# A change to a kernel

A Trainium2 kernel in raw Bass. Each change is traced through the code before it is run; then its result is given, and at the end why.

## The inputs

The reference program's inputs, by name, type and shape:

~~~text
x: float32 [32, 128, 128]
ctx_1024: float32 [32, 128, 128]
mask_1x1xSxS2_ik0: int32 [1, 1, 128, 128]
L0_attn_Wq: float32 [128, 128]
L0_attn_bq: float32 [128]
L0_attn_Wk: float32 [32, 128]
L0_attn_bk: float32 [32]
L0_attn_Wv: float32 [32, 128]
L0_attn_bv: float32 [32]
L0_attn_Wo: float32 [128, 128]
L0_attn_bo: float32 [128]
L0_xattn_w_q: float32 [128, 128]
L0_xattn_b_q: float32 [128]
L0_xattn_w_k: float32 [128, 128]
L0_xattn_b_k: float32 [128]
L0_xattn_w_v: float32 [128, 128]
L0_xattn_b_v: float32 [128]
L0_xattn_w_o: float32 [128, 128]
L0_xattn_b_o: float32 [128]
L0_ffn_sg_w: float32 [256, 128]
L0_ffn_su_w: float32 [256, 128]
L0_ffn_sd_w: float32 [128, 256]
L0_ffn_router_w: float32 [8, 128]
L0_ffn_routing_bias: float32 [8]
L0_ffn_wg: float32 [8, 256, 128]
L0_ffn_wu: float32 [8, 256, 128]
L0_ffn_wd: float32 [8, 128, 256]
L1_attn_Wq: float32 [1024, 128]
L1_attn_Wk: float32 [1024, 128]
L1_attn_Wv: float32 [1024, 128]
L1_attn_Wo: float32 [128, 1024]
L1_attn_rel_bias: float32 [32, 16]
L1_xattn_Wq: float32 [128, 128]
L1_xattn_bq: float32 [128]
L1_xattn_Wk: float32 [128, 128]
L1_xattn_bk: float32 [128]
L1_xattn_Wv: float32 [128, 128]
L1_xattn_bv: float32 [128]
L1_xattn_Wo: float32 [128, 128]
L1_xattn_bo: float32 [128]
L1_ffn_router_w: float32 [128, 8]
L1_ffn_w1: float32 [8, 128, 128]
L1_ffn_w2: float32 [8, 128, 128]
L1_ffn_shared_gate_up: float32 [128, 256]
L1_ffn_shared_down: float32 [128, 128]
L1_ffn_shared_gate_w: float32 [128, 1]
~~~

## The kernel

This version passes the check below. Parts that the changes do not touch are left out, as marked.

~~~python
from contextlib import ExitStack
from dataclasses import dataclass
from typing import Callable
import numpy as np
import concourse.bass as bass
from concourse import mybir
ALU = mybir.AluOpType
ACT = mybir.ActivationFunctionType
AX = mybir.AxisListType
F32 = mybir.dt.float32
F32R = mybir.dt.float32r
BF16 = mybir.dt.bfloat16
I32 = mybir.dt.int32
B, S, D = 32, 128, 128
# ... lines 15 to 18 left out
RING = 4
# ... lines 20 to 29 left out
FA, SA, LA, MA, VA = 5, 4, 3, 3, 3
# ... lines 31 to 35 left out
    def batch(self, mul, add=0):
# ... lines 37 to 39 left out
    def group(self, mul, add=0):
# ... lines 41 to 43 left out
    def turn(self, mul, add=0, ahead=0):
# ... lines 45 to 51 left out
def need(engine, semaphore, value):
    if isinstance(value, int) and value <= 0:
        return
    engine.wait_ge(semaphore, value)
# ... lines 56 to 128 left out
class Prepare:
# ... lines 130 to 160 left out
    def take_hi(self, nc, act, i, early_loaded, late_loaded, hi_made):
# ... lines 162 to 166 left out
        nc.scalar.copy(hi, whole).then_inc(hi_made, 1)
# ... lines 168 to 218 left out
class Opening:
# ... lines 220 to 284 left out
    def keep_table(self, nc, act, ps_rel):
        act.wait_ge(self.rel_made, 1)
        nc.scalar.copy(self.by_rel[:], ps_rel).then_inc(self.rel_ready, 1)
def head_attention(nc, sem, name, x_sb, norm, ident, identb, QK, layers, mask, scale, prepare, opening, make_lead, staging, make_follow, handed):
    with ExitStack() as ctx:
# ... lines 290 to 417 left out
        def sp_program(sp):
# ... lines 419 to 435 left out
            def emit(t):
# ... lines 437 to 459 left out
                to = layer_of(t, FA + 1)
                if kv_src[to] is not None and t.k % 2 == 0 and t.has(-2 * FA, 2 * NG_ALL - 4 - 2 * FA):
# ... lines 462 to 466 left out
                    sp.dma_start(kvT[p][:], kv_src[to][:, bass.ds(t.group(GT, (FA + 1 - to * NG) * GT), GT)]).then_inc(kv_loaded[p], 16)
# ... lines 468 to 652 left out
        def act_program(act):
# ... lines 654 to 662 left out
            def emit(t):
# ... lines 664 to 667 left out
                if nxt:
# ... lines 669 to 671 left out
                    nc.scalar.copy(shiftT[q][:], ps_shiftT).then_inc(shiftT_ready, 1)
                if prev:
                    act.wait_ge(pv_done, t.batch(UNITS, 0))
                    need(act, spread_turned, t.batch(1, -1))
                    nc.scalar.copy(oT_spread[:].rearrange("d u q -> d (u q)"), ps_pv[:, 0:2 * S]).then_inc(spread_ready, 1)
# ... lines 677 to 680 left out
                if front:
# ... lines 682 to 684 left out
                    nc.scalar.copy(xnT[slot(t, FA)][:], ps_xv[:, 0, :]).then_inc(xnT_ready, 1)
# ... lines 686 to 696 left out
                if t.k % 2 == 0 and t.has(-2 * VA, 2 * NG_ALL - 2 - 2 * VA):
# ... lines 698 to 701 left out
                    nc.scalar.copy(v_heads(V[slot(t, VA)])[:, :, :, 0:HD], ps_xv[:, 1, :].rearrange("s (j h d) -> s j h d", j=G, d=HD)).then_inc(v_ready, 1)
# ... lines 703 to 905 left out
def shared_heads(nc, sem, name, x_sb, norm, ident, folded, bias, ctx, bank_scores, bank_pT_v, bank_o, bank_xy, bank_k, bank_q):
# ... lines 907 to 992 left out
    def act_step(t):
        now = t.has(0, B - 1)
        front = t.k % 2 == 0 and t.has(-2 * FG, 2 * NG - 2 - 2 * FG)
        if now:
            act.wait_ge(pT_made, t.batch(1, 1))
            need(act, pv_done, t.batch(1, 0))
            nc.scalar.copy(probsT[:], ps_pT[:]).then_inc(pT_ready, 1)
        if front:
# ... lines 1001 to 1003 left out
            nc.scalar.copy(xnT[par(t, 2 * FG)][:], ps_xy[:, 0:GT]).then_inc(xT_ready, 1)
# ... lines 1005 to 1010 left out
        if front:
            for i, (dst, src) in enumerate(((Q, ps_q), (K, ps_k))):
# ... lines 1013 to 1015 left out
                nc.scalar.copy(dst[par(t, 2 * FG)][:], src[:]).then_inc(qk_ready, 1)
        if t.k % 2 == 1 and t.has(-1, 2 * NG - 3):
            act.wait_ge(v_made, t.group(1, 2))
            need(act, pv_done, t.batch(1, -1))
            nc.scalar.copy(V[par(t, 1)][:], ps_v[:]).then_inc(v_ready, 1)
# ... lines 1021 to 1079 left out
MT = MG * S
# ... lines 1081 to 1088 left out
    def uses(self, mul, add=0):
# ... lines 1090 to 1118 left out
def experts(nc, sem, name, x_sb, norm, ident, QK, w, small, matrices, layer, out, ctx, normed, over):
# ... lines 1120 to 1167 left out
    ps_y = psum("ps_y", [D, 2, MT])
    ps_gate = psum("ps_gate", [128, GATES, MT])
    ps_up = psum("ps_up", [128, UPS, MT])
    ps_xT = ps_y
    ps_cT = (ps_y[:, 1, :] if n_up == C else psum("ps_cT", [128, MT])[:]).rearrange("p (q s) -> p q s", q=4)
# ... lines 1173 to 1220 left out
        for these, semaphore in ((slice(0, HEAD_ROWS), share_head), (slice(HEAD_ROWS, rows), share_loaded[0])):
# ... lines 1222 to 1432 left out
    def act_front(act, t):
# ... lines 1434 to 1436 left out
        if t.has(0, NMG - 1):
# ... lines 1438 to 1440 left out
            nc.scalar.copy(xnT[t.k % 2], ps_xT[:, t.k % 2, :]).then_inc(xnT_ready, 1)
            nc.scalar.copy(xh[:, bass.ds(t.batch(MT), MT)], ps_xT[:, t.k % 2, :]).then_inc(xh_ready, 1)
# ... lines 1443 to 1452 left out
    def keep_combine(act, h):
        act.wait_ge(cT_made, h + 1)
        nc.scalar.copy(combineT[:, half_of(h, 4), :], ps_cT[:, half_of(h, 4), :]).then_inc(cT_ready, 1)
    def act_route(act):
        route_squash(act, 0)
    def act_rest(act):
# ... lines 1459 to 1465 left out
        def take_hi(t, c, group=0):
# ... lines 1467 to 1469 left out
            nc.scalar.copy(hidden_hi[b][:], hidden[b][:]).then_inc(hi_ready, 1)
# ... lines 1471 to 1476 left out
        def emit(t):
            now, prev = t.has(0, NMG - 1), t.has(1, NMG)
            for c in range(C):
# ... lines 1480 to 1485 left out
                if prev and c == EVAC_C + LAG - 1:
                    act.wait_ge(down_done, t.batch(C, 0))
                    need(act, y_turned, t.batch(1, 0))
                    nc.scalar.copy(yT[:], ps_y[:, (t.k - 1) % 2, :]).then_inc(y_copied, 1)
# ... lines 1490 to 1514 left out
    def pe_rest(pe):
# ... lines 1516 to 1533 left out
        def last_product(t, c):
# ... lines 1535 to 1542 left out
            three(ps_y[:, t.k % 2, :], down_hi[:, c, :], down_lo[:, c, :], hidden_hi[b][:], hidden_lo[b][:], c == 0, c == C - 1).then_inc(down_done, 1)
# ... lines 1544 to 1567 left out
                last = nc.tensor.transpose(ps_cT[:, q, :], combine[:, 2 * q:2 * q + 2].rearrange("s g e b -> s (g e b)"), ident[:])
            last.then_inc(cT_made, 1)
        pe.wait_ge(xl_ready, 2)
        for c in range(EARLY):
            first_products(Turn(None, FIRST), c, 1)
        pe.wait_ge(xh_ready, NMG - 1)
        turn_combine(0)
        for c in range(EARLY, LAG):
            first_products(Turn(None, FIRST), c, 1)
        pe_front(pe, Turn(None, NMG - 1))
        pair_steps(pe, emit, FIRST + 1, LOOP_FROM, LOOP_TO, LAST)
    return Follow(sp_start, None, None, sp_rest, None, pool_front, pool_rest, dve_front, dve_logits, dve_choose, dve_combine, dve_rest,
                  act_front, act_route, act_rest, pe_front, pe_rest)
W = S
HALF_B = B // 2
CLEARS = 13
PER_HALF = (HALF_B * S * 2 + EXP * (W - 1)) // W
COUNTS = 16
F = 256
def sparse_experts(nc, sem, name, x_sb, norm, ident, QK, w, small, matrices, ctx, normed, over, blank, ahead):
    def sb(label, shape, dt=F32, stack=ctx):
        return stack.enter_context(nc.sbuf_tensor(f"{name}_{label}", shape, dt))
    def psum(label, shape):
        return ctx.enter_context(nc.psum_tensor(f"{name}_{label}", shape, F32))
    router, router_bias, rank = small
    gate_up_hi, gate_up_lo, down = matrices
    xh, xl = sb("xh", [D, B * S], F32R), sb("xl", [D, B * S], F32R)
    xnT = [sb(f"xnT{p}", [D, MT]) for p in range(2)]
    logits = sb("logits", [S, B, EXP])
    probs = sb("probs", [S, B, EXP])
    hit = sb("hit", [S, B, EXP])
    others = sb("others", [S, B, EXP])
    chosen = sb("chosen", [S, 2, B, EXP])
    total, place, best = sb("total", [S, B]), sb("place", [S, B]), sb("best", [S, 2, B])
    many = sb("many", [S, 2, HALF_B + 1, EXP], BF16)
    tables = sb("tables", [S, COUNTS + EXP * EXP + PER_HALF + S])
    before, ones = sb("before", [S, S], BF16), sb("ones", [S, S], BF16)
    above = tables[:, 0:COUNTS]
    earlier = tables[:, COUNTS:COUNTS + EXP * EXP].rearrange("s (e i) -> s e i", e=EXP)
    starts = tables[:, COUNTS + EXP * EXP:COUNTS + EXP * EXP + PER_HALF]
    spare = [q[:, 0].rearrange("r h t -> r (h t)").bitcast(F32).rearrange("r (p c) -> r p c", p=2) for q in QK]
    xn = [spare[g // 2][:, g % 2].rearrange("s (a d) -> s a d", a=MG) for g in range(NMG)]
    more = sb("more", [S, EXP, COUNTS])
    tiles = sb("tiles", [S, EXP])
    base_of = sb("base_of", [S, EXP, EXP])
    base = sb("base", [S, EXP])
    where = sb("where", [S, HALF_B, EXP])
    slot = sb("slot", [S, 2, HALF_B])
    index = sb("index", [S, 2, B], I32)
    weight = sb("weight", [S, 2, B])
    ended = sb("ended", [S, PER_HALF, EXP])
    tile_of = sb("tile_of", [S, PER_HALF])
    expert_of = sb("expert_of", [S, 2, PER_HALF], I32)
    act_out = [sb(f"act_out{p}", [S, F]) for p in range(3)]
    hidden = [sb(f"hidden{p}", [S, F]) for p in range(3)]
    hT_hi = [sb(f"hT_hi{p}", [128, F], F32R) for p in range(3)]
    hT_lo = [sb(f"hT_lo{p}", [128, F], F32R) for p in range(3)]
    xs = [sb(f"xs{p}", [S, D]) for p in range(RING)]
    rh = [sb(f"rh{p}", [D, W], F32R) for p in range(3)]
    rl = [sb(f"rl{p}", [D, W], F32R) for p in range(3)]
    y_sb = [sb(f"y_sb{p}", [S, D]) for p in range(RING)]
    GATHERS = 8
    gathered = [sb(f"gathered{p}", [S, D]) for p in range(GATHERS)]
    stats, moments, var_eps = sb("stats", [S, B, 6]), sb("moments", [S, B, 2]), sb("var_eps", [S, B])
    xs_dram = [nc.dram_tensor(f"{name}_xs_dram{h}", (PER_HALF * W, D), F32).ap() for h in range(2)]
    y_dram = [nc.dram_tensor(f"{name}_y_dram{h}", (PER_HALF * W, D), F32).ap() for h in range(2)]
    ps_y0 = psum("ps_y0", [S, MT])
    ps_xT = psum("ps_xT", [D, 2, MT])
    ps_gu = psum("ps_gu", [S, 2, 2 * F])
    ps_hT = psum("ps_hT", [128, 2, MT])
    ps_y1 = psum("ps_y1", [S, MT])
    ps_y = [ps_y1, ps_y0]
    ps_logits = ps_y0[:].rearrange("s (b e) -> s b e", e=SLOTS)
    ps_where = [ps_xT[:, h, 0:(HALF_B + 1) * EXP].rearrange("s (b e) -> s b e", e=EXP) for h in range(2)]
    small_loaded, preset, blanked, cleared = sem("small_loaded"), sem("preset"), sem("blanked"), sem("cleared")
    xn_ready, xT_made, xnT_ready, xh_ready, xl_ready = sem("xn_ready"), sem("xT_made"), sem("xnT_ready"), sem("xh_ready"), sem("xl_ready")
    logits_made, route_step, squashed, marked = sem("logits_made"), sem("route_step"), sem("squashed"), sem("marked")
    counted, placed, mapped = sem("counted"), sem("placed"), sem("mapped")
    scattered = [sem.keep(f"scattered{h}") for h in range(2)]
    xs_loaded = [sem(f"xs_loaded{p}") for p in range(RING)]
# ... lines 1648 to 1653 stand in the diff
    SHARED = 32
    ROUTED = 2 * PER_HALF
    UNITS_ALL = B + ROUTED
    TURN_IN, LAG, TURN_H = 5, 3, 1
    FIRST, LAST = -LAG, UNITS_ALL
    SECOND = {"logits": 0, "squash": 1, "find0": 3, "mark0": 4, "find1": 5, "mark1": 6, "count": 7, "place": 8, "map": 10}
    MIX_FROM, MIX_EACH = SHARED + PER_HALF + 6, 2
    MIX_LAST = LAST + 1
    def routed(u):
        return SHARED <= u < SHARED + ROUTED
    def batch_of(u):
        return u if u < SHARED else u - ROUTED
    def unit_of(b):
        return b if b < SHARED else b + ROUTED
    def exists(u):
        return 0 <= u < UNITS_ALL
    def half_of(u):
        return (u - SHARED) // PER_HALF
    def rows_of(dram, u):
        j = (u - SHARED) % PER_HALF
        return dram[half_of(u)][j * W:(j + 1) * W]
    def stored_of(u):
        return (u - SHARED) // RING + 1
    def half(h, n):
        return slice(h * n // 2, (h + 1) * n // 2)
    def sp_start(sp):
        for dst, src in ((router, w["router"]), (router_bias, w["router_bias"]), (rank, w["rank"])):
            sp.dma_start(dst[:], src).then_inc(small_loaded, 16)
    def sp_tables(sp):
        sp.wait_ge(xnT_ready, 2)
        sp.dma_start(tables[:], w["tables"]).then_inc(small_loaded, 16)
    def pool_blank(pool):
        nc.gpsimd.memset(blank, 0.0).then_inc(blanked, 1)
    def sp_clear(sp, i):
        if i == 0:
            sp.wait_ge(blanked, 1)
        n = 6 * B
        for dram in xs_dram:
            to = dram.rearrange("(p r) d -> p (r d)", p=S).rearrange("p (k n) -> p k n", n=n)
            sp.dma_start(to[:, 2 * i:2 * i + 2, :], blank.unsqueeze(1).to_broadcast([S, 2, n])).then_inc(cleared, 16)
    def sp_rest(sp):
        over(sp)
        for u in range(SHARED - 8, UNITS_ALL + 1):
            n = u + 8
            if exists(n) and routed(n):
                sp.wait_ge(scattered[half_of(n)], 16 * 2 * HALF_B)
                need(sp, rT_made, n - SHARED - RING + 1)
                sp.dma_start(xs[n % RING][:], rows_of(xs_dram, n)).then_inc(xs_loaded[n % RING], 16)
            n = u - 1
            if exists(n) and routed(n):
                sp.wait_ge(y_out, n + 1)
                sp.dma_start(rows_of(y_dram, n), y_sb[n % RING][:]).then_inc(y_stored[n % RING], 16)
    def pool_front(pool, t):
        if t.k == -1:
            pool.sem_inc(xl_ready, 1)
        if t.has(0, NMG - 1):
            pool.wait_ge(xh_ready, t.batch(1, 2))
            tokens = bass.ds(t.batch(MT), MT)
            nc.gpsimd.tensor_tensor(xl[:, tokens], xnT[t.k % 2][:], xh[:, tokens].bitcast(F32), ALU.subtract).then_inc(xl_ready, 1)
    def pool_rest(pool):
        over(pool)
        ahead.lead.pool(At(None, ahead.steps()[0]))
        pool.wait_ge(cleared, 32 * CLEARS)
        for h in range(2):
            pool.wait_ge(placed, h + 1)
            pool.wait_ge(xn_ready, NMG // 2 * (h + 1))
            for b in range(h * HALF_B, (h + 1) * HALF_B):
                if b == 2:
                    pool_front(pool, Turn(None, NMG - 1))
                if b > h * HALF_B:
                    pool.wait_ge(scattered[h], 16 * 2 * (b - h * HALF_B))
                for choice in range(2):
                    pool.indirect_dma_start(xs_dram[h], bass.IndirectOffsetOnAxis(index[:, choice, b:b + 1], 0), xn[b // MG][:, b % MG, :], None).then_inc(scattered[h], 16)
        for h in range(2):
            for p in range(RING):
                last = max(u for u in range(SHARED, SHARED + (h + 1) * PER_HALF) if u % RING == p)
                pool.wait_ge(y_stored[p], 16 * stored_of(last))
            for b in range(h * HALF_B, (h + 1) * HALF_B):
                for n in range(2 * b - 2, 2 * b):
                    if n >= 0:
# ... lines 1734 to 1760 left out
        dve.wait_ge(logits_made, 1 + (h + 1) * NMG // 2)
        nc.vector.tensor_tensor(logits[:, these], ps_logits[:, these, 0:EXP], router_bias[:, 0:EXP].unsqueeze(1).to_broadcast([S, HALF_B, EXP]),
                                ALU.add).then_inc(squashed, 1)
    def route_find(dve, h, choice):
        these = half(h, B)
        source, top = (probs, others)[choice][:, these], best[:, choice, these]
        if choice == 0:
            dve.wait_ge(squashed, 2 * h + 2)
        did(nc.vector.tensor_reduce(top, source, AX.X, ALU.max))
        did(nc.vector.tensor_tensor(hit[:, these], source, per_token(top), ALU.is_equal))
        did(nc.vector.tensor_tensor(hit[:, these], hit[:, these], rank[:].unsqueeze(1).to_broadcast([S, HALF_B, EXP]), ALU.mult))
    def route_mark(dve, h, choice):
        these = half(h, B)
        mark = chosen[:, choice, these]
        did(nc.vector.tensor_reduce(place[:, these], hit[:, these], AX.X, ALU.max))
        did(nc.vector.tensor_tensor(mark, hit[:, these], per_token(place[:, these]), ALU.is_equal))
        if choice == 0:
            did(nc.vector.tensor_tensor(others[:, these], probs[:, these], mark, ALU.subtract))
            did(nc.vector.tensor_tensor(others[:, these], others[:, these], mark, ALU.subtract))
    def route_count(dve, h):
        these = half(h, B)
        nc.vector.tensor_tensor(many[:, h, 0:HALF_B, :], chosen[:, 0, these], chosen[:, 1, these], ALU.add).then_inc(marked, 1)
    def route_place(dve, h):
        these = half(h, B)
        dve.wait_ge(counted, h + 1)
        if h == 0:
            dve.wait_ge(cleared, 32 * CLEARS)
        did(nc.vector.tensor_tensor(more[:], ps_where[h][:, HALF_B, :].unsqueeze(2).to_broadcast([S, EXP, COUNTS]),
                                    above.unsqueeze(1).to_broadcast([S, EXP, COUNTS]), ALU.is_gt))
        did(nc.vector.tensor_reduce(tiles[:], more[:], AX.X, ALU.add))
        did(nc.vector.tensor_tensor(base_of[:], tiles[:].unsqueeze(1).to_broadcast([S, EXP, EXP]), earlier, ALU.mult))
        did(nc.vector.tensor_reduce(base[:], base_of[:], AX.X, ALU.add))
        did(nc.vector.tensor_tensor(where[:], ps_where[h][:, 0:HALF_B, :], base[:].unsqueeze(1).to_broadcast([S, HALF_B, EXP]), ALU.add))
        for choice in range(2):
            did(nc.vector.tensor_tensor(hit[:, these], where[:], chosen[:, choice, these], ALU.mult))
            did(nc.vector.tensor_reduce(slot[:, choice], hit[:, these], AX.X, ALU.add))
        nc.vector.tensor_copy(index[:, :, these], slot[:]).then_inc(placed, 1)
    def route_map(dve, h):
        these = half(h, B)
        did(nc.vector.tensor_scalar(tiles[:], tiles[:], float(W), None, ALU.mult))
        did(nc.vector.tensor_tensor(base[:], base[:], tiles[:], ALU.add))
        did(nc.vector.tensor_tensor(ended[:], base[:].unsqueeze(1).to_broadcast([S, PER_HALF, EXP]),
                                    starts.unsqueeze(2).to_broadcast([S, PER_HALF, EXP]), ALU.is_le))
        did(nc.vector.tensor_reduce(tile_of[:], ended[:], AX.X, ALU.add))
        did(nc.vector.tensor_scalar(tile_of[:], tile_of[:], float(EXP - 1), None, ALU.min))
        nc.vector.tensor_scalar(expert_of[:, h, :], tile_of[:], 1.0, None, ALU.add).then_inc(mapped, 1)
        did(nc.vector.tensor_tensor(total[:, these], best[:, 0, these], best[:, 1, these], ALU.add))
        did(nc.vector.reciprocal(total[:, these], total[:, these]))
        did(nc.vector.tensor_tensor(weight[:, :, these], best[:, :, these], total[:, these].unsqueeze(1).to_broadcast([S, 2, HALF_B]), ALU.mult))
    def dve_logits(dve):
        nc.vector.memset(many[:], 0.0).then_inc(preset, 1)
        nc.vector.memset(ones[:], 1.0).then_inc(preset, 1)
        dve.wait_ge(small_loaded, 64)
        nc.vector.tensor_copy(before[:], tables[:, COUNTS + EXP * EXP + PER_HALF:]).then_inc(preset, 1)
        dve.wait_ge(preset, 3)
        route_logits(dve, 0)
    def dve_choose(dve):
        route_find(dve, 0, 0)
        route_mark(dve, 0, 0)
    def dve_combine(dve):
        route_find(dve, 0, 1)
        route_mark(dve, 0, 1)
        route_count(dve, 0)
    def dve_rest(dve):
        over(dve)
        route_place(dve, 0)
        def make_hidden(u):
            dve.wait_ge(act_ready, u + 1)
            need(dve, hT_made, u - 2)
            nc.vector.tensor_tensor(hidden[u % 3][:], act_out[u % 3][:], ps_gu[:, u % 2, F:], ALU.mult).then_inc(hidden_ready, 1)
        def take_lo(u):
            dve.wait_ge(hi_ready, u + 1)
            need(dve, last_done, u - 2)
            nc.vector.tensor_tensor(hT_lo[u % 3][:], ps_hT[:, u % 2, 0:F], hT_hi[u % 3][:].bitcast(F32), ALU.subtract).then_inc(lo_ready, 1)
        def take_x_lo(u):
            n = u - SHARED
            dve.wait_ge(rh_ready, n + 1)
            need(dve, first_done, u - 2)
            nc.vector.tensor_tensor(rl[n % 3][:], ps_xT[:, n % 2, 0:W], rh[n % 3][:].bitcast(F32), ALU.subtract).then_inc(rl_ready, 1)
        def take_out(u):
# ... lines 1841 to 1852 stand in the diff
            for choice in range(2):
                n = 2 * b + choice
                dve.wait_ge(loaded[n % GATHERS], 16 * (n // GATHERS + 1))
                if choice == 1:
                    dve.wait_ge(mixed, n)
                nc.vector.scalar_tensor_tensor(row(x_sb, b), gathered[n % GATHERS][:], weight[:, choice, b:b + 1], row(x_sb, b), ALU.mult, ALU.add).then_inc(mixed, 1)
            dve.wait_ge(mixed, 2 * b + 2)
            nc.vector.bn_stats(stats[:, b, :], row(x_sb, b)).then_inc(stats_taken, 1)
            dve.wait_ge(stats_taken, b + 1)
            nc.vector.bn_aggr(moments[:, b, :], stats[:, b, :]).then_inc(moments_ready, 1)
        for u in range(FIRST, LAST + 1):
            if exists(u - 1):
                take_out(u - 1)
            if exists(u + LAG):
                make_hidden(u + LAG)
            if exists(u + TURN_H):
                take_lo(u + TURN_H)
            if exists(u + TURN_IN) and routed(u + TURN_IN):
                take_x_lo(u + TURN_IN)
            if u == 0:
                route_map(dve, 0)
            if u == SECOND["logits"]:
                route_logits(dve, 1)
            if u == SECOND["find0"]:
                route_find(dve, 1, 0)
            if u == SECOND["mark0"]:
                route_mark(dve, 1, 0)
            if u == SECOND["find1"]:
                route_find(dve, 1, 1)
            if u == SECOND["mark1"]:
                route_mark(dve, 1, 1)
                route_count(dve, 1)
            if u == SECOND["place"]:
                route_place(dve, 1)
            if u == SECOND["map"]:
                route_map(dve, 1)
            if (u - MIX_FROM) % MIX_EACH == 0 and 0 <= u - MIX_FROM < MIX_EACH * HALF_B:
                mix((u - MIX_FROM) // MIX_EACH)
            if 0 <= u - MIX_LAST <= LAST - MIX_LAST:
                mix(HALF_B + u - MIX_LAST)
        dve.wait_ge(rstd_ready, 2)
        left = list(range(HALF_B + LAST - MIX_LAST + 1, B))
        for k in ahead.steps():
            ahead.lead.dve(At(None, k))
            if left:
                mix(left.pop(0))
        for b in left:
            mix(b)
        dve.wait_ge(moments_ready, B)
        dve.wait_ge(rstd_ready, 4)
    def act_front(act, t):
        if t.k == -1:
            act.sem_inc(xnT_ready, 1)
            act.sem_inc(xh_ready, 1)
        if t.has(0, NMG - 1):
            act.wait_ge(xT_made, t.batch(1, 1))
            need(act, logits_made, t.batch(1, 0))
            need(act, xl_ready, t.batch(1, 0))
            nc.scalar.copy(xnT[t.k % 2][:], ps_xT[:, t.k % 2, :]).then_inc(xnT_ready, 1)
            nc.scalar.copy(xh[:, bass.ds(t.batch(MT), MT)], ps_xT[:, t.k % 2, :]).then_inc(xh_ready, 1)
    def route_squash(act, h):
        these = half(h, B)
        act.wait_ge(squashed, 2 * h + 1)
        nc.scalar.activation(probs[:, these], logits[:, these], ACT.Sigmoid).then_inc(squashed, 1)
    def act_route(act):
        route_squash(act, 0)
    def act_rest(act):
        over(act)
        def squash(u):
            act.wait_ge(first_done, u + 1)
            need(act, hidden_ready, u - 2)
            nc.scalar.activation(act_out[u % 3][:], ps_gu[:, u % 2, 0:F], ACT.Silu).then_inc(act_ready, 1)
        def take_hi(u):
            act.wait_ge(hT_made, u + 1)
            need(act, last_done, u - 2)
            nc.scalar.copy(hT_hi[u % 3][:], ps_hT[:, u % 2, 0:F]).then_inc(hi_ready, 1)
        def take_x_hi(u):
            n = u - SHARED
# ... lines 1931 to 1937 stand in the diff
                take_hi(u + TURN_H)
            if exists(u + TURN_IN) and routed(u + TURN_IN):
                take_x_hi(u + TURN_IN)
            if u == FIRST:
                act_front(act, Turn(None, NMG - 1))
            if u == SECOND["squash"]:
                route_squash(act, 1)
        act.wait_ge(hi_ready, UNITS_ALL)
        for k in ahead.steps():
            ahead.lead.act(At(None, k))
    def pe_front(pe, t):
        if t.k == -1:
            pe.wait_ge(small_loaded, 48)
            pe.sem_inc(logits_made, 1)
        if t.has(0, NMG - 1):
            pe.wait_ge(xn_ready, t.batch(1, 1))
            need(pe, xh_ready, t.batch(1, 0))
            for j in range(MG):
                last = nc.tensor.transpose(ps_xT[:, t.k % 2, j * S:(j + 1) * S], xn[t.k][:, j, :], ident[:])
            last.then_inc(xT_made, 1)
        if t.has(1, NMG):
            pe.wait_ge(xnT_ready, t.batch(1, 1))
            if t.k == NMG // 2 + 1:
                pe.wait_ge(squashed, 1)
            for j in range(MG):
                last = nc.tensor.matmul(ps_logits[:, bass.ds(t.batch(MG, j - MG), 1), :].rearrange("s a e -> s (a e)"),
                                        xnT[(t.k - 1) % 2][:, j * S:(j + 1) * S], router[:], start=True, stop=True)
            last.then_inc(logits_made, 1)
    def pe_rest(pe):
        over(pe)
        expert = {}
        def first_products(u):
            if routed(u):
                n = u - SHARED
                if n % PER_HALF == 0:
                    pe.wait_ge(mapped, n // PER_HALF + 1)
                expert[u] = pe.value_load(expert_of[0:1, half_of(u), n % PER_HALF:n % PER_HALF + 1], min_val=1, max_val=EXP)
                high, low = (m[:, bass.ds(expert[u] * 4, 4), :].rearrange("d a f -> d (a f)") for m in (gate_up_hi, gate_up_lo))
                pe.wait_ge(rl_ready, n + 1)
                x_hi, x_lo = rh[n % 3][:], rl[n % 3][:]
            else:
                high, low = (m[:, 0:4, :].rearrange("d a f -> d (a f)") for m in (gate_up_hi, gate_up_lo))
                b = batch_of(u)
                pe.wait_ge(xl_ready, 2 + b // MG)
                x_hi, x_lo = (v[:, b * S:(b + 1) * S] for v in (xh, xl))
            need(pe, hidden_ready, u - 1)
            out = ps_gu[:, u % 2, :]
            nc.tensor.matmul(out, x_hi, high, start=True, stop=False, skip_group_check=True)
            nc.tensor.matmul(out, x_hi, low, start=False, stop=False, skip_group_check=True)
            nc.tensor.matmul(out, x_lo, high, start=False, stop=True, skip_group_check=True).then_inc(first_done, 1)
        def turn_h(u):
            pe.wait_ge(hidden_ready, u + 1)
            need(pe, lo_ready, u - 1)
            for c in range(2):
                last = nc.tensor.transpose(ps_hT[:, u % 2, c * W:(c + 1) * W], hidden[u % 3][:, c * 128:(c + 1) * 128], ident[:])
            last.then_inc(hT_made, 1)
        def last_products(u):
            pe.wait_ge(lo_ready, u + 1)
            need(pe, y_out, u - 1)
            if u == 1:
                pe.wait_ge(squashed, 3)
            out = ps_y[u % 2][:, 0:2 * D]
            for c in range(2):
                at = bass.ds(expert[u] * 2 + c, 1) if routed(u) else slice(c, c + 1)
                both = down[:, at].rearrange("f a p d -> f (a p d)")
                these = slice(c * W, (c + 1) * W)
                nc.tensor.matmul(out, hT_hi[u % 3][:, these], both, start=c == 0, stop=False, skip_group_check=True)
                last = nc.tensor.matmul(out, hT_lo[u % 3][:, these], both, start=False, stop=c == 1, skip_group_check=True)
            last.then_inc(last_done, 1)
        def turn_in(u):
            n = u - SHARED
            pe.wait_ge(xs_loaded[n % RING], 16 * (n // RING + 1))
            need(pe, rl_ready, n - 1)
            if n < 2:
                pe.wait_ge(placed, 2)
                pe.wait_ge(xh_ready, NMG + 1)
            nc.tensor.transpose(ps_xT[:, n % 2, 0:W], xs[n % RING][:], ident[:]).then_inc(rT_made, 1)
        def count(h):
            pe.wait_ge(marked, h + 1)
            pe.wait_ge(xh_ready, NMG + h)
# ... lines 2018 to 2023 left out
        for u in range(FIRST, LAST + 1):
            if exists(u + LAG):
                first_products(u + LAG)
            if exists(u + TURN_H):
                turn_h(u + TURN_H)
            if exists(u):
                last_products(u)
            if exists(u + TURN_IN) and routed(u + TURN_IN):
# ... lines 2032 to 2039 left out
        pe.wait_ge(last_done, UNITS_ALL)
# ... lines 2041 to 2225 left out
~~~

## The check

Each version is built for the chip and then run in the instruction-level simulator with its race detector on. The run must end, and the outputs must be finite and agree with the reference within bounds. A version can fail by a data race, a semaphore race, a deadlock, NaN or inf, wrong values, a read of memory that it has not written, or a refusal by the build. The simulator fills memory that was never written with NaN and refuses most reads of bytes that still belong to an earlier tile. The race detector takes semaphore waits and drains, with what follows from them, as order. Queue order serves between TensorE's matmuls and transposes, except in the row-tile case below; on another engine it does not order a compute instruction's write after an earlier compute instruction's read, whatever the distance. It also counts as data races, when nothing orders them, two engines on one PSUM bank and 32-partition quadrant, reads included; two matmuls from different row tiles of one tiling mode into one bank and quadrant; and two Pool instructions in which different Q7 cores both read or both write the same 16 partitions, the cores being counted from each operand's start partition. A wait on an engine's compute instruction covers its earlier compute instructions. Most reads of SBUF or PSUM bytes last written under another tensor's name are refused, padding included.

## Change 1, to the kernel above

~~~diff
--- before.py
+++ after.py
@@ -1648,6 +1648,7 @@
     rT_made, rh_ready, rl_ready = sem("rT_made"), sem("rh_ready"), sem("rl_ready")
     first_done, act_ready, hidden_ready, hT_made = sem("first_done"), sem("act_ready"), sem("hidden_ready"), sem("hT_made")
     hi_ready, lo_ready, last_done, half_added, y_out = sem("hi_ready"), sem("lo_ready"), sem("last_done"), sem("half_added"), sem("y_out")
+    high_copied = sem("high_copied")
     y_stored = [sem(f"y_stored{p}") for p in range(RING)]
     loaded = [sem.keep(f"gathered{p}") for p in range(GATHERS)]
     mixed, stats_taken, moments_ready, var_ready, rstd_ready = sem("mixed"), sem("stats_taken"), sem("moments_ready"), sem("var_ready"), sem("rstd_ready")
@@ -1841,12 +1842,12 @@
             dve.wait_ge(last_done, u + 1)
             high, low = ps_y[u % 2][:, 0:D], ps_y[u % 2][:, D:2 * D]
             to = y_sb[u % RING][:] if routed(u) else row(x_sb, batch_of(u))
+            if not routed(u):
+                nc.vector.tensor_tensor(to, high, to, ALU.add).then_inc(half_added, 1)
             if routed(u):
-                need(dve, y_stored[u % RING], 16 * (stored_of(u) - 1))
-                nc.vector.tensor_copy(to, high).then_inc(half_added, 1)
+                dve.wait_ge(high_copied, u - SHARED + 1)
             else:
-                nc.vector.tensor_tensor(to, high, to, ALU.add).then_inc(half_added, 1)
-            dve.wait_ge(half_added, u + 1)
+                dve.wait_ge(half_added, u + 1)
             nc.vector.tensor_tensor(to, low, to, ALU.add).then_inc(y_out, 1)
         def mix(b):
             dve.wait_ge(y_out, unit_of(b) + 1)
@@ -1931,7 +1932,13 @@
             act.wait_ge(rT_made, n + 1)
             need(act, first_done, u - 2)
             nc.scalar.copy(rh[n % 3][:], ps_xT[:, n % 2, 0:W]).then_inc(rh_ready, 1)
+        def take_high(u):
+            act.wait_ge(last_done, u + 1)
+            need(act, y_stored[u % RING], 16 * (stored_of(u) - 1))
+            nc.scalar.copy(y_sb[u % RING][:], ps_y[u % 2][:, 0:D]).then_inc(high_copied, 1)
         for u in range(FIRST, LAST + 1):
+            if exists(u - 1) and routed(u - 1):
+                take_high(u - 1)
             if exists(u + LAG):
                 squash(u + LAG)
             if exists(u + TURN_H):
~~~

### Trace

1. Hunks, in order.
 - Hunk 1 adds the semaphore `high_copied`, made by `sem(...)` like its neighbours.
 - Hunk 2 changes DVE `take_out(u)`. For routed u the `y_stored` wait and the `tensor_copy(to, high)` go, and a wait on `high_copied` comes in. For shared u the add from `high` and its `half_added` wait stay. The final add of `low` and the `y_out` increment stay.
 - Hunk 3 adds ACT `take_high(u)`: wait `last_done`, wait `y_stored[u % RING]`, copy `ps_y[u % 2][:, 0:D]` to `y_sb[u % RING]`, increment `high_copied`.
 - Hunk 4 calls it first in ACT's loop body, for routed `u - 1`.

2. Ranges. `SHARED = 32` and `B = 32`. Units 0..31 are shared and `UNITS_ALL = B + ROUTED`, so units 32..UNITS_ALL-1 are all routed. No shared unit follows a routed one.

3. Does `half_added` still reach its waits, now that routed units no longer increment it? `dve.wait_ge(half_added, u + 1)` runs only for u = 0..31. Trip u=0 increments to 1 and waits 1; u=31 increments to 32 and waits 32. Routed units neither increment nor wait. The counts are exact.

4. Does `high_copied` count correctly? ACT increments once per routed unit, in order. Unit 32 gives 1 and DVE waits `32 - 32 + 1 = 1`. Unit 50 gives 19 and DVE waits 19. The last unit, UNITS_ALL-1, is taken by ACT at loop index `LAST = UNITS_ALL`, which `range(FIRST, LAST + 1)` includes; it gives ROUTED, the value DVE waits for. There is one incrementing engine, and no other printed line uses the name.

5. Operands. `ps_y0` and `ps_y1` are [S, MT] in F32. Rows read `0:D` are 512 bytes, inside one 2 KiB bank. Destination `y_sb` is F32 in SBUF, [S, D]. ScalarE may read PSUM and write SBUF, as the Trainium skill's PSUM page states, and the shapes are both [128, 128]. The same form of copy stands in `take_hi`. Copy is a filler function in every activation set, so Silu and Copy do not clash. The value is the fp32 high half, unchanged in meaning.

6. Can ACT read the PSUM bank while another engine uses it? For unit u the bank is `ps_y[u % 2]`.
 - PE writes it before: `act.wait_ge(last_done, u + 1)` covers the last of the four matmuls, and with it the earlier ones.
 - PE writes it next in `last_products(u + 2)`, after `need(pe, y_out, u + 1)`. That y_out is DVE's add for unit u, which follows `wait_ge(high_copied, u - SHARED + 1)`. So the ACT read precedes the PE write.
 - DVE reads `low` of the same bank only after `high_copied`, so the two readers do not meet.
 - DVE's preceding read of that bank, for unit u-2, precedes PE's write of u through `y_out`, and hence ACT's read.
 - PE working on u+1 uses the other of `ps_y1`/`ps_y0`, a different bank.
 For u=32 the bank's previous reader is `take_out(30)` on DVE, covered by the same `y_out` chain. `ps_logits` shares `ps_y0`, and its last printed read is route_logits(1) at u=0, ordered by `squashed` before unit 1. It ended long before unit 32.

7. SBUF `y_sb[u % 4]`. First trip: unit 32 has `stored_of` 1, so the wait value is 0 and `need` skips it; no earlier writer in the slot exists among the printed lines. Unit 36 waits 16, the store of unit 32 complete. That store followed `sp.wait_ge(y_out, 33)`, so it also follows DVE's in-place add of unit 32. Hence both the DMA's read and DVE's write of the slot precede ACT's write. A middle trip, unit 52: `stored_of = 6`, wait 80, the fifth store on slot 0, unit 48. DVE then reads and writes the slot after `high_copied`, and SP stores after `y_out`. Every link is a semaphore.

8. The removed DVE `y_stored` wait: is anything else of DVE's covered only by it? DVE's write of `y_sb` follows `high_copied`, which follows ACT's `y_stored` wait, so the order carries over. `mix` reads `gathered`, guarded by its own `loaded` waits. Nothing depends on the lost wait directly.

9. Could two stores of one slot meet the same `y_stored` wait? The store of unit u+4 is issued after `y_out` of u+4, which needs ACT's wait for unit u's store. At most one DMA on that semaphore is in flight. Pool's `pool.wait_ge(y_stored[p], ...)` sees the same chain, merely running through ACT.

10. Deadlock. ACT index u now begins by waiting for `last_products(u - 1)`, PE index u-1. That PE trip does, in order:
 - `first_products(u + 2)`, needing hidden of unit u, DVE index u-3;
 - `turn_h(u)`, needing the same;
 - `last_products(u - 1)`, needing lo of unit u-1 (DVE index u-2, from ACT `take_hi(u - 1)` at ACT index u-2) and y_out of unit u-3 (DVE index u-2, from `take_high(u - 3)` at ACT index u-2).
 All lie behind ACT index u. DVE index u waits for ACT index u's `take_high(u - 1)`, the first thing ACT does there. DVE's later `act_ready` at that index comes from ACT's `squash(u + 3)`, whose PE product needs hidden of unit u+1 from DVE index u-2. No cycle.

11. Could the `y_stored` wait stall through SP's queue? Take ACT index 37, unit 36: it needs the store of unit 32, issued at SP index 33. Before it SP loads n=41, needing `rT_made >= 41 - 32 - 3 = 6`, unit 37, which PE turns at index 32 (`TURN_IN = 5`). PE index 32 lies behind ACT 37. In general the store of m needs PE index m, while ACT waits at index m+5. At the half change SP needs `scattered[1]`, which Pool issues after `placed` 2 at DVE index 10; with PER_HALF at least 32 by its formula, SP reaches that at index 56 or later. In the last trips `exists(n)` drops the loads, so only stores remain.

12. ACT's neighbours: take_high precedes squash and writes only `y_sb`, which ACT touches nowhere else. `route_squash` at u=1 comes before any routed unit, so the two do not interact. At the tail ACT goes on to `ahead.lead.act` after its last copy, whose inputs were complete through `last_done`.

13. Left out: how `sem` allots and clears semaphores. The total cannot be formed. One compute semaphore is added, made like `half_added`.

14. Weighing. The riskiest new access is ACT's read of `ps_y[u % 2]` beside DVE and PE. `dve.wait_ge(high_copied, u - SHARED + 1)` closes it against DVE, and `need(pe, y_out, u - 1)` against PE. The slot write is closed by ACT's `need(act, y_stored[u % RING], ...)`. Residual doubt lies in the unseen semaphore allocator. The version is expected to pass.

Verdict before the run: it passes the check (chance of passing: 88 in 100).

### Result

The version passed the check. It also gave the right result on a Trainium2 chip.

## Why change 1 passed

A near version failed with a semaphore race:

~~~text
SemaphoreRace: Activation (I-11940) increments semaphore 210:experts0_half_added from 32 to 33 and is not ordered after DVE (I-6620)'s wait for it >= 32, which can be met by DVE (I-6618) (incremented it to 32) and also by this update: on hardware the wait may pass after either.
~~~

From that version to this one:

~~~diff
--- before.py
+++ after.py
@@ -1649,4 +1649,5 @@
     first_done, act_ready, hidden_ready, hT_made = sem("first_done"), sem("act_ready"), sem("hidden_ready"), sem("hT_made")
     hi_ready, lo_ready, last_done, half_added, y_out = sem("hi_ready"), sem("lo_ready"), sem("last_done"), sem("half_added"), sem("y_out")
+    high_copied = sem("high_copied")
     y_stored = [sem(f"y_stored{p}") for p in range(RING)]
     loaded = [sem.keep(f"gathered{p}") for p in range(GATHERS)]
@@ -1844,5 +1845,8 @@
             if not routed(u):
                 nc.vector.tensor_tensor(to, high, to, ALU.add).then_inc(half_added, 1)
-            dve.wait_ge(half_added, u + 1)
+            if routed(u):
+                dve.wait_ge(high_copied, u - SHARED + 1)
+            else:
+                dve.wait_ge(half_added, u + 1)
             nc.vector.tensor_tensor(to, low, to, ALU.add).then_inc(y_out, 1)
         def mix(b):
@@ -1932,5 +1936,5 @@
             act.wait_ge(last_done, u + 1)
             need(act, y_stored[u % RING], 16 * (stored_of(u) - 1))
-            nc.scalar.copy(y_sb[u % RING][:], ps_y[u % 2][:, 0:D]).then_inc(half_added, 1)
+            nc.scalar.copy(y_sb[u % RING][:], ps_y[u % 2][:, 0:D]).then_inc(high_copied, 1)
         for u in range(FIRST, LAST + 1):
             if exists(u - 1) and routed(u - 1):
~~~

The most fragile place is the switch from shared to routed units, where the high half changes writer. Up to unit 31, DVE adds `high` itself and waits `half_added`; from unit 32 ACT copies it.

In the near version ACT incremented `half_added` too. The message shows its update from 32 to 33 unordered with DVE's `wait for it >= 32`, the wait of unit 31. The code explains it. ACT's copy for unit 32 waits `last_done` 33. Before that product PE has `need(pe, y_out, u - 1)`, which is `y_out` 31, unit 30's add. It also has `lo_ready` 33, which DVE gives at index 31, while `take_out(31)` comes at index 32. So nothing orders ACT's increment after unit 31's wait or after the increment that this wait counts, and two increments could meet it. The rule is in the message; the check only names a semaphore race as a failure.

Here `.then_inc(high_copied, 1)` leaves DVE as the only printed incrementer of `half_added`, and ACT alone increments `high_copied`. `dve.wait_ge(high_copied, u - SHARED + 1)` asks 1 for unit 32, the value of exactly that unit's copy.

That wait also orders ACT's PSUM read before DVE's read of `low`, and through `y_out` before PE's next write of the bank. `need(act, y_stored[u % RING], ...)` keeps the slot safe.

The trace in hindsight. Steps 3 and 4 decided it: `half_added` stops at 32 with DVE alone, and `high_copied` has "one incrementing engine". Step 6 adds the bank order, step 7 the slot order.

One number in step 11 is false: it puts `placed` 2 at DVE index 10, but `SECOND["place"]` is 8, so `route_place(dve, 1)` runs at index 8; 10 is `SECOND["map"]`. The conclusion stands, since SP reaches that wait at index 56 or later. Step 1 also counts four hunks where the diff has three; its "Hunk 4" is the end of the third.

For unit 36 ACT index 37 needs the store at SP index 33, whose load of 41 needs `rT_made` 6, turned at PE index 32.

Step 13 rested on left-out lines, the allocation of semaphores. The pass settles that doubt for this build, and the chip run gave the right result. The trace did not discuss the shared-semaphore alternative that the near version ran.

To carry over. When part of a counted step moves to another engine, check whether both engines would increment one semaphore: at the handover, the new engine's first increment must be ordered after the old engine's last wait or after the increments that wait counted, or use a semaphore of its own with the count restarted.
